# A change to a kernel

A Trainium2 kernel in Tile for eight cores. Each change is traced through the code before it is run; then its result is given, and at the end why.

## The reference

~~~python
import numpy as np
import jax
import jax.numpy as jnp
def _softmax(x, axis=-1):
    return jax.nn.softmax(x, axis=axis)
def _gelu(x):
    return jax.nn.gelu(x, approximate=True)
def _silu(x):
    return jax.nn.silu(x)
def _sigmoid(x):
    return jax.nn.sigmoid(x)
def _layernorm(x, axis=-1, eps=1e-05):
    m = jnp.mean(x, axis=axis, keepdims=True)
    v = jnp.var(x, axis=axis, keepdims=True)
    return (x - m) / jnp.sqrt(v + eps)
def _scatter_add(tgt, idx, src, axis=0):
    return tgt.at[idx].add(src)
def _segment_sum(src, seg, n):
    return jax.ops.segment_sum(src, seg, n)
kernel_name = 'mk_recurrent_d1_jaxref_r4_cca3bb'
def setup_float32(seed: int=0):
    np.random.seed(seed)
    _w = jnp.asarray
    def _L0_attn_setup():
        import jax, jax.numpy as jnp
        import numpy as np
        BATCH, SEQ, D_MODEL, N_HEADS, D_HEAD = (2, 512, 512, 16, 128)
        ATTN_SCALE = np.sqrt(D_HEAD).astype(np.float32)
        IGNORE = jnp.float32(-100000.0)
        key = jax.random.key(0)
        ks = jax.random.split(key, 5)
        init = 1.0 / np.sqrt(D_MODEL)
        return {'x': jax.random.normal(ks[0], (BATCH, SEQ, D_MODEL), jnp.float32), 'W_Q': jax.random.normal(ks[1], (N_HEADS, D_MODEL, D_HEAD), jnp.float32) * init, 'W_K': jax.random.normal(ks[2], (N_HEADS, D_MODEL, D_HEAD), jnp.float32) * init, 'W_V': jax.random.normal(ks[3], (N_HEADS, D_MODEL, D_HEAD), jnp.float32) * init, 'W_O': jax.random.normal(ks[4], (N_HEADS, D_HEAD, D_MODEL), jnp.float32) * init, 'b_Q': jnp.zeros((N_HEADS, D_HEAD), jnp.float32), 'b_K': jnp.zeros((N_HEADS, D_HEAD), jnp.float32), 'b_V': jnp.zeros((N_HEADS, D_HEAD), jnp.float32), 'b_O': jnp.zeros((D_MODEL,), jnp.float32)}
    _L0_attn_in = _L0_attn_setup()
    def _L0_ffn_setup():
        import jax, jax.numpy as jnp
        import numpy as np
        HIDDEN = 512
        INTER = 1408
        B, S = (2, 512)
        def _ternary(key, shape):
            return jax.random.randint(key, shape, -1, 2).astype(jnp.float32)
        key = jax.random.key(0)
        ks = jax.random.split(key, 7)
        x = jax.random.normal(ks[0], (B, S, HIDDEN), dtype=jnp.float32)
        gate_w = _ternary(ks[1], (INTER, HIDDEN))
        up_w = _ternary(ks[2], (INTER, HIDDEN))
        down_w = _ternary(ks[3], (HIDDEN, INTER))
        gate_s = jax.random.uniform(ks[4], (INTER,), minval=0.01, maxval=0.1, dtype=jnp.float32)
        up_s = jax.random.uniform(ks[5], (INTER,), minval=0.01, maxval=0.1, dtype=jnp.float32)
        down_s = jax.random.uniform(ks[6], (HIDDEN,), minval=0.01, maxval=0.1, dtype=jnp.float32)
        return {'x': x, 'gate_w': gate_w, 'up_w': up_w, 'down_w': down_w, 'gate_s': gate_s, 'up_s': up_s, 'down_s': down_s}
    _L0_ffn_in = _L0_ffn_setup()
    _d = {'L0_attn_x': _L0_attn_in['x'], 'L0_attn_W_Q': _L0_attn_in['W_Q'], 'L0_attn_W_K': _L0_attn_in['W_K'], 'L0_attn_W_V': _L0_attn_in['W_V'], 'L0_attn_W_O': _L0_attn_in['W_O'], 'L0_attn_b_Q': _L0_attn_in['b_Q'], 'L0_attn_b_K': _L0_attn_in['b_K'], 'L0_attn_b_V': _L0_attn_in['b_V'], 'L0_attn_b_O': _L0_attn_in['b_O'], 'L0_ffn_gate_w': _L0_ffn_in['gate_w'], 'L0_ffn_up_w': _L0_ffn_in['up_w'], 'L0_ffn_down_w': _L0_ffn_in['down_w'], 'L0_ffn_gate_s': _L0_ffn_in['gate_s'], 'L0_ffn_up_s': _L0_ffn_in['up_s'], 'L0_ffn_down_s': _L0_ffn_in['down_s']}
    _x0 = _d['L0_attn_x']
    _d['L0_attn_x'] = jax.random.normal(jax.random.fold_in(jax.random.key(0), 1), (4, 512, 512), dtype=_x0.dtype)
    del _x0
    return _d
def reference_float32(L0_attn_x, L0_attn_W_Q, L0_attn_W_K, L0_attn_W_V, L0_attn_W_O, L0_attn_b_Q, L0_attn_b_K, L0_attn_b_V, L0_attn_b_O, L0_ffn_gate_w, L0_ffn_up_w, L0_ffn_down_w, L0_ffn_gate_s, L0_ffn_up_s, L0_ffn_down_s):
    def _L0_attn_ref(x, W_Q, W_K, W_V, W_O, b_Q, b_K, b_V, b_O):
        import jax, jax.numpy as jnp
        import numpy as np
        BATCH, SEQ, D_MODEL, N_HEADS, D_HEAD = (2, 512, 512, 16, 128)
        ATTN_SCALE = np.sqrt(D_HEAD).astype(np.float32)
        IGNORE = jnp.float32(-100000.0)
        q = jnp.einsum('bpd,hde->bphe', x, W_Q) + b_Q
        k = jnp.einsum('bpd,hde->bphe', x, W_K) + b_K
        v = jnp.einsum('bpd,hde->bphe', x, W_V) + b_V
        scores = jnp.einsum('bqhe,bkhe->bhqk', q, k) / ATTN_SCALE
        S = x.shape[1]
        causal = jnp.tril(jnp.ones((S, S), bool))
        scores = jnp.where(causal, scores, IGNORE)
        attn = jax.nn.softmax(scores, axis=-1)
        z = jnp.einsum('bkhe,bhqk->bqhe', v, attn)
        out = jnp.einsum('bqhe,hed->bqd', z, W_O) + b_O
        return out
    def _L0_ffn_ref(x, gate_w, up_w, down_w, gate_s, up_s, down_s):
        import jax, jax.numpy as jnp
        import numpy as np
        HIDDEN = 512
        INTER = 1408
        B, S = (2, 512)
        def _ternary(key, shape):
            return jax.random.randint(key, shape, -1, 2).astype(jnp.float32)
        b, s, h = x.shape
        xf = x.reshape(b * s, h)
        g = jnp.einsum('th,ih->ti', xf, gate_w) * gate_s
        u = jnp.einsum('th,ih->ti', xf, up_w) * up_s
        hdn = jax.nn.silu(g) * u
        out = jnp.einsum('ti,hi->th', hdn, down_w) * down_s
        return out.reshape(b, s, -1)
    x = L0_attn_x
    xn = _layernorm(x, axis=-1)
    s = _L0_attn_ref(xn, L0_attn_W_Q, L0_attn_W_K, L0_attn_W_V, L0_attn_W_O, L0_attn_b_Q, L0_attn_b_K, L0_attn_b_V, L0_attn_b_O)
    g = _silu(_L0_ffn_ref(xn, L0_ffn_gate_w, L0_ffn_up_w, L0_ffn_down_w, L0_ffn_gate_s, L0_ffn_up_s, L0_ffn_down_s))
    x = x + s * g
    return x
_drawn_inputs = setup_float32
def setup_float32(seed=0):
    import zlib
    import numpy as np
    out = dict(_drawn_inputs(seed))
    spreads = {'L0_attn_b_Q': (0.0, 0.315),
     'L0_attn_b_K': (0.0, 0.8),
     'L0_attn_b_V': (0.0, 0.1),
     'L0_attn_b_O': (0.0, 0.1)}
    factors = {}
    for name, (base, spread) in spreads.items():
        noise = np.random.default_rng([zlib.crc32(name.encode()), seed]).standard_normal(out[name].shape)
        drawn = base * np.exp(spread * noise) if base else spread * noise
        out[name] = jnp.asarray(drawn.astype(out[name].dtype))
    for name, factor in factors.items():
        out[name] = (out[name] * factor).astype(out[name].dtype)
    return out
def setup_inputs():
    return {k: jnp.asarray(v).astype(jnp.bfloat16) for k, v in setup_float32(0).items()}
def reference(**inputs):
    out = reference_float32(**{k: v.astype(jnp.float32) for k, v in inputs.items()})
    return jax.tree.map(lambda v: v.astype(jnp.bfloat16), out)
~~~

## The kernel

This version passes the check below.

~~~python
import math
import concourse.bass as bass
import concourse.libnrt as libnrt
from concourse import mybir
from concourse.masks import make_identity
from concourse.replica_groups import get_dma_mask_from_physical
AF = mybir.ActivationFunctionType
ALU = mybir.AluOpType
AX = mybir.AxisListType
ET = mybir.EngineType
BF = mybir.dt.bfloat16
F32 = mybir.dt.float32
ALL = ("core_a", "core_b", "hbm")
NH = 8
NI = 176
NC_I = 11
SC = 1.0 / math.sqrt(128.0)
LO, HI = 1e-25, 1e20
def input_shard_spec():
    return {
        "L0_attn_x": (("core_a", "core_b"), None, None),
        "L0_attn_W_Q": ("hbm", None, None),
        "L0_attn_W_K": ("hbm", None, None),
        "L0_attn_W_V": ("hbm", None, None),
        "L0_attn_W_O": ("hbm", None, None),
        "L0_attn_b_Q": ("hbm", None),
        "L0_attn_b_K": ("hbm", None),
        "L0_attn_b_V": ("hbm", None),
        "L0_ffn_gate_w": (ALL, None),
        "L0_ffn_up_w": (ALL, None),
        "L0_ffn_down_w": (ALL, None),
        "L0_ffn_gate_s": (ALL,),
        "L0_ffn_up_s": (ALL,),
        "L0_ffn_down_s": (ALL,),
    }
def _target(arm, r):
    node = arm.pa.node_id
    lg = arm.logical - arm.logical % 8 + r
    pa = libnrt.PhysicalAddress.from_phys(libnrt.logical_to_physical_core_id(lg, node), node)
    return pa, get_dma_mask_from_physical(arm.pa.phys, pa.phys)
def _nbits(m):
    return bin(m).count("1")
def kernel(tc, ins, outs):
    nc = tc.nc
    I = {k[3:]: v for k, v in ins.items()}
    out = outs[0]
    x = I["attn_x"]
    with tc.sbuf_pool(name="const", bufs=1) as cp, tc.sbuf_pool(name="work", bufs=3) as wp, \
            tc.psum_pool(name="ps", bufs=2) as pp:
        x_sb = cp.tile([128, 4, 512], BF, name="x_sb")
        xm = cp.tile([128, 2, 512], BF, name="xm")
        vec = cp.tile([16, 128], BF, name="vec")
        gw = cp.tile([88, 2, 512], BF, name="gw")
        uw = cp.tile([88, 2, 512], BF, name="uw")
        raw = cp.tile([128, 2, 4, 176], BF, name="raw")
        gub = cp.tile([128, 2, 176], BF, name="gub")
        dw = cp.tile([64, 1408], BF, name="dw")
        fsc = cp.tile([64, 1], BF, name="fsc")
        fsf = cp.tile([64, 1], F32, name="fsf")
        WQ = cp.tile([128, NH, 512], BF, name="WQ")
        WK = cp.tile([128, NH, 512], BF, name="WK")
        WV = cp.tile([128, NH, 512], BF, name="WV")
        WO = cp.tile([128, NH, 512], BF, name="WO")
        bO = cp.tile([128, 512], BF, name="bO")
        mine = cp.tile([128, 2112], BF, name="mine")
        every = cp.tile([128, 8, 2112], BF, name="every")
        xn = cp.tile([128, 4, 512], BF, name="xn")
        xnT = cp.tile([128, 4, 512], BF, name="xnT")
        xnTm = cp.tile([128, 4, 256], BF, name="xnTm")
        bVb = cp.tile([128, NH, 128], BF, name="bVb")
        acc = cp.tile([128, 4, 512], F32, name="acc")
        sp = cp.tile([128, 4, 512], BF, name="sp")
        srecv = cp.tile([128, 2, 512], BF, name="srecv")
        stot = cp.tile([128, 2, 512], BF, name="stot")
        yg = cp.tile([128, 2, 512], BF, name="yg")
        gr = cp.tile([128, 8, 2, 512], BF, name="gr")
        for t, eng in ((0, nc.sync), (1, nc.scalar), (3, nc.sync), (2, nc.sync)):
            eng.dma_start(out=x_sb[:, t, :], in_=x[0, 128 * t:128 * t + 128, :])
        for w, wname in ((gw, "ffn_gate_w"), (uw, "ffn_up_w")):
            nc.sync.dma_start(out=w[:], in_=I[wname].rearrange("(a p) d -> p a d", a=2))
        def wload(dst, name, lo, hi):
            nc.sync.dma_start(out=dst[:, lo:hi, :],
                              in_=I[name][lo:hi].rearrange("h (p c) e -> p h (c e)", p=128))
        for lo, hi in ((0, 1), (1, 2), (2, 4), (4, 6), (6, 7), (7, 8)):
            wload(WQ, "attn_W_Q", lo, hi)
            wload(WK, "attn_W_K", lo, hi)
            wload(WV, "attn_W_V", lo, hi)
            if lo == 0:
                for k, bname in enumerate(("attn_b_Q", "attn_b_K")):
                    nc.sync.dma_start(out=vec[8 * k:8 * k + 8, :], in_=I[bname][:, :])
                nc.sync.dma_start(out=bVb[:], in_=I["attn_b_V"].rearrange("(o h) e -> o h e", o=1).broadcast_to([128, NH, 128]))
                for k, sname in enumerate(("ffn_gate_s", "ffn_up_s")):
                    nc.sync.dma_start(out=gub[:, k, :],
                                      in_=I[sname].rearrange("(o i) -> o i", o=1).broadcast_to([128, 176]))
            if lo == 1:
                nc.sync.dma_start(out=dw[:], in_=I["ffn_down_w"][:, :])
            if lo in (0, 1, 2, 6):
                lo, hi = (4, 8) if lo == 6 else (lo, hi)
                nc.sync.dma_start(out=WO[:, lo:hi, :], in_=I["attn_W_O"][lo:hi].rearrange("h e d -> e h d"))
        nc.sync.dma_start(out=bO[:], in_=I["attn_b_O"].rearrange("(o d) -> o d", o=1).broadcast_to([128, 512]))
        warm = cp.tile([128, 128], BF, name="warm")
        nc.vector.memset(warm[:], 0.0)
        tiny = cp.tile([128, 1], F32, name="tiny")
        nc.vector.memset(tiny[:], 1.0)
        mhalf = cp.tile([128, 1], F32, name="mhalf")
        nc.vector.memset(mhalf[:], -0.5)
        ident = cp.tile([128, 128], BF, name="ident")
        mv = cp.tile([128, 4, 2], F32, name="mv")
        rstd = cp.tile([128, 4], F32, name="rstd")
        ve = cp.tile([128, 1], F32, name="ve")
        nmean = cp.tile([128, 1], F32, name="nmean")
        bcol = cp.tile([128, 16], F32, name="bcol")
        stt = cp.tile([128, 3, 9], F32, name="stt")
        scr = cp.tile([128, 512], BF, name="scr")
        etiny = cp.tile([128, 2], F32, name="etiny")
        def warmup(n):
            pwm = pp.tile([128, 128], F32, name="z", bufs=1)
            for _ in range(n):
                nc.tensor.matmul(pwm[:], warm[:], warm[:], start=True, stop=True)
        def bn(t):
            nc.vector.bn_stats(stt[:, t, 0:6], x_sb[:, t, :])
        def aggr(t):
            nc.vector.bn_aggr(mv[:, t, :], stt[:, t, :])
        def rsq(t):
            var = mv[:, t, 1:2]
            if t == 3:
                nc.gpsimd.tensor_scalar(out=ve[:], in0=var, scalar1=1e-5, scalar2=None, op0=ALU.add)
                var = ve[:]
            nc.gpsimd.tensor_tensor(out=rstd[:, t:t + 1], in0=var, in1=mhalf[:], op=ALU.pow)
        def apply(t):
            nc.vector.tensor_scalar(out=xn[:, t, :], in0=x_sb[:, t, :], scalar1=mv[:, t, 0:1],
                                    scalar2=rstd[:, t:t + 1], op0=ALU.subtract, op1=ALU.mult)
        def act_mean(t):
            nc.scalar.activation(scr[:], x_sb[:, t, :], AF.Copy, scale=1.0 / 512, accum_out=mv[:, t, 0:1])
            nc.scalar.mul(nmean[:], mv[:, t, 0:1], -1.0 / math.sqrt(512.0))
        def act_var(t):
            nc.scalar.activation(scr[:], x_sb[:, t, :], AF.Square, bias=nmean[:], scale=1.0 / math.sqrt(512.0),
                                 accum_out=mv[:, t, 1:2])
        pxs = {}
        def xtr(t):
            px = pxs[t] = (pp.tile([128, 4, 128], BF, name="pt") if t in (0, 3) else
                           pp.tile([128, 4, 128], BF, name="z", bufs=1))
            xv = xn[:, t, :].rearrange("p (d c) -> p d c", c=4)
            for c in range(4):
                nc.tensor.transpose(px[:, c, :], xv[:, :, c], ident[:])
        def xev(t, eng):
            if t == 0:
                for c in (0, 2):
                    nc.scalar.copy(out=xnT[:, c:c + 2, 0:128], in_=pxs[t][:, c:c + 2, :])
                return
            (nc.vector.tensor_copy if eng == "v" else nc.scalar.copy)(out=xnT[:, :, 128 * t:128 * t + 128], in_=pxs[t][:])
        p0 = {}
        def proj0(t):
            lo, hi = 128 * t, 128 * t + 128
            for nm, W, cs in ((("q", WQ, (0, 1)), ("k", WK, (0, 1)), ("q", WQ, (2, 3)), ("k", WK, (2, 3)), ("v", WV, range(4)))
                              if t == 0 else (("q", WQ, range(4)), ("k", WK, range(4)), ("v", WV, range(4)))):
                if nm not in p0:
                    p0[nm] = pp.tile([128, 512], F32, name="s", bufs=3)
                for c in cs:
                    w, xx = W[:, 0, 128 * c:128 * c + 128], xnT[:, c, lo:hi]
                    if nm == "v":
                        w, xx = xx, w
                    nc.tensor.matmul(p0[nm][:, lo:hi], w, xx, start=c == 0, stop=c == 3)
        pgu = [pp.tile([128, 4, 256], BF, name="pj") for _ in range(2)]
        def gu_tr(k, a):
            wv = (gw, uw)[k][:, a, :].rearrange("p (d c) -> p d c", c=4)
            for c in range(4):
                nc.tensor.transpose(pgu[k][:, c, 88 * a:88 * a + 88], wv[:, :, c], ident[0:88, 0:88])
        def gu_ev(k):
            nc.scalar.copy(out=raw[:, k, :, :], in_=pgu[k][:, :, 0:176])
        def gu_scale(k):
            nc.gpsimd.tensor_tensor(out=mine[:, 704 * k:704 * k + 704].rearrange("p (c i) -> p c i", c=4),
                                    in0=raw[:, k, :, :], in1=gub[:, k, :].unsqueeze(1).broadcast_to([128, 4, 176]),
                                    op=ALU.mult)
        with tc.manual_schedule(engines={ET.PE, ET.DVE, ET.Activation, ET.Pool}):
            nc.scalar.activation(etiny[:, 0:1], tiny[:], AF.Exp)
            nc.vector.memset(stt[:, :, 6:8], 0.0)
            nc.vector.memset(stt[:, :, 8:9], 512 * 1e-5)
            make_identity(nc, ident[:])
            cap = cp.tile([128, 128], BF, name="cap")
            nc.gpsimd.memset(cap[:], 3e38)
            nc.gpsimd.affine_select(out=cap[:], in_=cap[:], pattern=[[1, 128]], compare_op=ALU.is_ge, fill=0.0,
                                    base=0, channel_multiplier=-1)
            warmup(36)
            act_mean(3)
            bn(0)
            aggr(0)
            rsq(0)
            bn(1)
            aggr(1)
            rsq(1)
            apply(0)
            act_var(3)
            rsq(3)
            gu_tr(0, 0)
            xtr(0)
            xev(0, "a")
            gu_tr(0, 1)
            gu_tr(1, 0)
            gu_tr(1, 1)
            apply(1)
            bn(2)
            aggr(2)
            rsq(2)
            mask = cp.tile([128, 512], BF, name="mask")
            nc.gpsimd.memset(mask[:], 0.0)
            nc.gpsimd.affine_select(out=mask[:, 384:512], in_=mask[:, 384:512], pattern=[[-1, 128]],
                                    compare_op=ALU.is_ge, fill=1e30, base=0, channel_multiplier=1)
            pid_p = nc.gpsimd.partition_id()
            half_p = pid_p % 2
            nc.gpsimd.dma_start(out=fsc[:], in_=I["ffn_down_s"].rearrange("(p a) -> p a", a=1))
            nc.gpsimd.dma_start(out=xm[:], in_=x[0, bass.ds(half_p * 256, 256), :].rearrange("(t p) d -> p t d", p=128))
            xtr(1)
            proj0(0)
            xev(1, "a")
            apply(3)
            xtr(3)
            proj0(1)
            xev(3, "a")
            gu_ev(0)
            gu_ev(1)
            apply(2)
            xtr(2)
            pv = pp.tile([128, 16], BF, name="pt")
            nc.tensor.transpose(pv[:], vec[:], ident[0:16, 0:16])
            xev(2, "v")
            proj0(3)
            nc.vector.tensor_scalar(out=bcol[:, 0:8], in0=pv[:, 0:8], scalar1=SC, scalar2=None, op0=ALU.mult)
            nc.vector.tensor_copy(out=bcol[:, 8:16], in_=pv[:, 8:16])
            proj0(2)
        def ffn_scale():
            gu_scale(0)
            gu_scale(1)
            nc.gpsimd.tensor_copy(out=fsf[:], in_=fsc[:])
            dv = dw[:].rearrange("p (r i) -> p r i", r=8)
            for lo, hi, i0, i1 in ((0, 1024, 0, 128), (1024, 1408, 128, 176)):
                nc.gpsimd.tensor_scalar(out=ds_[:, lo:hi].rearrange("p (r i) -> p r i", r=8), in0=dv[:, :, i0:i1],
                                        scalar1=fsf[:], scalar2=None, op0=ALU.mult)
        def ffn_down():
            pw = pp.tile([128, NC_I, 64], BF, name="pt")
            for c in range(NC_I):
                nc.tensor.transpose(pw[:, c, :], ds_[:, 128 * c:128 * c + 128], ident[0:64, 0:64])
            nc.scalar.copy(out=mine[:, 1408:2112].rearrange("p (c h) -> p c h", c=NC_I), in_=pw[:])
        ds_ = cp.tile([64, 1408], BF, name="ds_")
        ffn_scale()
        with tc.collective(replica_groups=[list(range(8))], shared_outs=[every[:], srecv[:], gr[:]], sems=5) as cc:
            sW, sS, sA, sB, sC = cc.sems
            ev = every
            left = cp.tile([128, 2, 4, 384], BF, name="left")
            ones = cp.tile([128, 1], BF, name="ones")
            nc.gpsimd.memset(ones[:], 1.0)
            ri = cp.tile([128, 4 * NH], F32, name="ri")
            TOFF = (0, 512, 896, 1152)
            st_ = {h: {} for h in range(NH)}
            def proj_q(h):
                pq = pp.tile([128, 512], F32, name="pj")
                for c in range(4):
                    nc.tensor.matmul(pq[:], WQ[:, h, 128 * c:128 * c + 128], xnT[:, c, :], start=c == 0, stop=c == 3)
                return pq
            def evac_q(h, pq):
                QT = wp.tile([128, 512], BF, name="QT")
                nc.scalar.activation(QT[:], pq[:], AF.Identity, bias=bcol[:, h:h + 1], scale=SC)
                st_[h]["QT"] = QT
            def proj_k(h):
                pk = pp.tile([128, 512], F32, name="pj")
                for c in range(4):
                    nc.tensor.matmul(pk[:], WK[:, h, 128 * c:128 * c + 128], xnT[:, c, :], start=c == 0, stop=c == 3)
                evac_k(h, pk)
            def evac_k(h, pk):
                KT = wp.tile([128, 512], BF, name="KT")
                nc.scalar.activation(KT[:], pk[:], AF.Identity, bias=bcol[:, 8 + h:9 + h])
                st_[h]["KT"] = KT
            def proj_v(h):
                pvv = pp.tile([128, 4, 128], F32, name="pj")
                for t in range(4):
                    for c in range(4):
                        nc.tensor.matmul(pvv[:, t, :], xnT[:, c, 128 * t:128 * t + 128],
                                         WV[:, h, 128 * c:128 * c + 128], start=c == 0, stop=c == 3)
                evac_v(h, pvv[:])
            def evac_v(h, pvv):
                V = st_[h]["V"] = wp.tile([128, 4, 128], BF, name="V")
                nc.vector.tensor_tensor(out=V[:], in0=pvv, in1=bVb[:, h, :].unsqueeze(1).broadcast_to([128, 4, 128]), op=ALU.add)
            def scores(h, js):
                d = st_[h]
                if "PT" not in d:
                    d["PT"] = wp.tile([128, 1280], BF, name="PT", bufs=2)
                PT = d["PT"]
                o0, o1 = TOFF[js[0]], TOFF[js[-1]] + 512 - 128 * js[-1]
                ps = pp.tile([128, 512], F32, name="s", bufs=3)
                for j in js:
                    n = 512 - 128 * j
                    o = TOFF[j] - o0
                    nc.tensor.matmul(ps[:, o:o + n], d["KT"][:, 128 * j:128 * j + 128], d["QT"][:, 128 * j:512],
                                     start=True, stop=True)
                nc.scalar.activation(PT[:, o0:o1], ps[:, 0:o1 - o0], AF.Exp)
                for j in js:
                    nc.vector.tensor_tensor(out=PT[:, TOFF[j]:TOFF[j] + 128], in0=PT[:, TOFF[j]:TOFF[j] + 128],
                                            in1=cap[:], op=ALU.min)
            def sums(h, eng=nc.gpsimd):
                PT = st_[h]["PT"]
                sm = st_[h]["sm"] = wp.tile([128, 384], BF, name="sm", bufs=2)
                eng.tensor_tensor(out=sm[:], in0=PT[:, 128:512], in1=PT[:, 512:896], op=ALU.add)
                eng.tensor_tensor(out=sm[:, 128:384], in0=sm[:, 128:384], in1=PT[:, 896:1152], op=ALU.add)
                eng.tensor_tensor(out=sm[:, 256:384], in0=sm[:, 256:384], in1=PT[:, 1152:1280], op=ALU.add)
            def rowsum(h):
                pr = pp.tile([128, 4], F32, name="pt") if h < NH - 1 else pp.tile([128, 4], F32, name="s", bufs=3)
                for i in range(4):
                    src = st_[h]["sm"][:, 128 * i - 128:128 * i] if i else st_[h]["PT"][:, 0:128]
                    nc.tensor.matmul(pr[:, i:i + 1], src, ones[:], start=True, stop=True)
                nc.vector.reciprocal(ri[:, 4 * h:4 * h + 4], pr[:])
            def pvmm(h):
                d = st_[h]
                pz = pp.tile([128, 512], F32, name="z", bufs=1)
                for j in range(4):
                    n = 512 - 128 * j
                    nc.tensor.matmul(pz[:, 128 * j:512], d["V"][:, j, :], d["PT"][:, TOFF[j]:TOFF[j] + n],
                                     start=j == 0, stop=j == 3)
                d["zT"] = wp.tile([128, 512], BF, name="zT", bufs=2)
                nc.scalar.copy(out=d["zT"][:], in_=pz[:])
            def w_o(h, ts, r=None, tag="pt", aside=False):
                for t in ts:
                    pw = pp.tile([128, 512], F32, name=tag, bufs=None if tag == "pt" else 1)
                    nc.tensor.matmul(pw[:], st_[h]["zT"][:, 128 * t:128 * t + 128], WO[:, h, :], start=True, stop=True)
                    dst = (sp if h == NH - 1 else acc)[:, t, :]
                    sc = 1.0 if r is None else r[:, 4 * h + t:4 * h + t + 1]
                    if aside:
                        tmp = wp.tile([128, 512], F32, name="tmp", bufs=2)
                        nc.scalar.activation(tmp[:], pw[:], AF.Copy, scale=sc)
                        nc.gpsimd.tensor_tensor(out=dst, in0=tmp[:], in1=acc[:, t, :], op=ALU.add)
                    elif h == 0:
                        nc.vector.tensor_scalar(out=dst, in0=pw[:], scalar1=sc, scalar2=None, op0=ALU.mult)
                    else:
                        nc.vector.scalar_tensor_tensor(out=dst, in0=pw[:], scalar=sc, in1=acc[:, t, :], op0=ALU.mult, op1=ALU.add)
            def safe_attention():
                POFF = (0, 128, 384, 768)
                QT, KT, P, PT, V, zT = (cp.tile(sh, BF, name="safe_" + nm) for nm, sh in (
                    ("QT", [128, 512]), ("KT", [128, 512]), ("P", [128, 1280]), ("PT", [128, 1280]),
                    ("V", [128, 4, 128]), ("zT", [128, 512])))
                mn, rs, rc = (cp.tile([128, 4], F32, name="safe_" + nm) for nm in ("mn", "rs", "rc"))
                nc.vector.memset(acc[:], 0.0)
                with tc.For_i(0, NH, 1) as h:
                    wq, wk, wv, wo, bv = (w[:, bass.ds(h, 1), :].rearrange("p o e -> p (o e)") for w in (WQ, WK, WV, WO, bVb))
                    bq, bk = bcol[:, bass.ds(h, 1)], bcol[:, bass.ds(h + 8, 1)]
                    for dst, w, bias, sc in ((QT, wq, bq, SC), (KT, wk, bk, 1.0)):
                        pq = pp.tile([128, 512], F32, name="pj")
                        for c in range(4):
                            nc.tensor.matmul(pq[:], w[:, 128 * c:128 * c + 128], xnT[:, c, :], start=c == 0, stop=c == 3)
                        nc.scalar.activation(dst[:], pq[:], AF.Identity, bias=bias, scale=sc)
                    pvv = pp.tile([128, 4, 128], F32, name="pj")
                    for t in range(4):
                        for c in range(4):
                            nc.tensor.matmul(pvv[:, t, :], xnT[:, c, 128 * t:128 * t + 128], wv[:, 128 * c:128 * c + 128],
                                             start=c == 0, stop=c == 3)
                    nc.vector.tensor_tensor(out=V[:], in0=pvv[:], in1=bv.unsqueeze(1).broadcast_to([128, 4, 128]), op=ALU.add)
                    for i in range(4):
                        n = 128 * (i + 1)
                        ps = pp.tile([128, 512], F32, name="s", bufs=3)
                        nc.tensor.matmul(ps[:, :n], QT[:, 128 * i:128 * i + 128], KT[:, :n], start=True, stop=True)
                        nc.vector.scalar_tensor_tensor(out=ps[:, :n], in0=ps[:, :n], scalar=-1.0, in1=mask[:, 512 - n:512],
                                                       op0=ALU.mult, op1=ALU.add)
                        nc.vector.tensor_reduce(out=mn[:, i:i + 1], in_=ps[:, :n], op=ALU.min, axis=AX.X)
                        nc.scalar.activation(P[:, POFF[i]:POFF[i] + n], ps[:, :n], AF.Exp, bias=mn[:, i:i + 1], scale=-1.0,
                                             accum_out=rs[:, i:i + 1])
                    nc.vector.reciprocal(rc[:], rs[:])
                    for i in range(4):
                        n = 128 * (i + 1)
                        nc.vector.tensor_scalar(out=P[:, POFF[i]:POFF[i] + n], in0=P[:, POFF[i]:POFF[i] + n],
                                                scalar1=rc[:, i:i + 1], scalar2=None, op0=ALU.mult)
                    for js in ((0, 1), (2, 3)):
                        o0, o1 = TOFF[js[0]], TOFF[js[-1]] + 512 - 128 * js[-1]
                        pa = pp.tile([128, 1024], BF, name="pt")
                        for j in js:
                            for i in range(j, 4):
                                o = TOFF[j] - o0 + 128 * (i - j)
                                nc.tensor.transpose(pa[:, o:o + 128], P[:, POFF[i] + 128 * j:POFF[i] + 128 * j + 128], ident[:])
                        nc.vector.tensor_copy(out=PT[:, o0:o1], in_=pa[:, 0:o1 - o0])
                    pz = pp.tile([128, 512], F32, name="s", bufs=3)
                    for j in range(4):
                        nc.tensor.matmul(pz[:, 128 * j:512], V[:, j, :], PT[:, TOFF[j]:TOFF[j] + 512 - 128 * j],
                                         start=j == 0, stop=j == 3)
                    nc.scalar.copy(out=zT[:], in_=pz[:])
                    for t in range(4):
                        pw = pp.tile([128, 512], F32, name="pt")
                        nc.tensor.matmul(pw[:], zT[:, 128 * t:128 * t + 128], wo, start=True, stop=True)
                        nc.vector.tensor_tensor(out=acc[:, t, :], in0=pw[:], in1=acc[:, t, :], op=ALU.add)
                nc.vector.tensor_copy(out=sp[:], in_=acc[:])
                nc.scalar.activation(etiny[:, 1:2], tiny[:], AF.Silu)
            ok = cp.tile([128, 2, 4 * NH], F32, name="ok")
            okb = cp.tile([128, 1], BF, name="okb")
            flag = cp.tile([1, 1], mybir.dt.int32, name="flag")
            def check_a():
                nc.vector.tensor_scalar(out=ok[:, 0, :], in0=ri[:], scalar1=LO, scalar2=None, op0=ALU.is_ge)
                nc.vector.scalar_tensor_tensor(out=ok[:, 1, :], in0=ri[:], scalar=HI, in1=ok[:, 0, :], op0=ALU.is_le, op1=ALU.mult)
                nc.vector.tensor_reduce(out=okb[:], in_=ok[:, 1, :], op=ALU.min, axis=AX.X)
            def check_b():
                pf = pp.tile([1, 1], F32, name="pt")
                nc.tensor.matmul(pf[:], okb[:], ones[:], start=True, stop=True)
                nc.vector.tensor_scalar(out=flag[:], in0=pf[:], scalar1=127.5, scalar2=None, op0=ALU.is_lt)
                return flag
            with tc.manual_schedule(engines={ET.PE, ET.DVE, ET.Activation}):
                evac_q(0, p0["q"])
                evac_k(0, p0["k"])
                evac_v(0, p0["v"][:].rearrange("p (t e) -> p t e", t=4))
                evac_q(1, proj_q(1))
                scores(0, (0,))
                scores(0, (1,))
                proj_k(1)
                scores(0, (2, 3))
                proj_v(1)
            sums(0, nc.vector)
            for h in range(1, NH - 1):
                scores(h, (0,))
                scores(h, (1,))
                if h > 1:
                    w_o(h - 2, (2,), ri)
                evac_q(h + 1, proj_q(h + 1))
                scores(h, (2, 3))
                sums(h)
                if h > 1:
                    w_o(h - 2, (3,), ri)
                pvmm(h - 1)
                proj_k(h + 1)
                rowsum(h - 1)
                if h == 2:
                    ffn_down()
                    nW = cc.remote_dma_broadcast_einops(every[:], mine[:], remote_sem=sW, repeat="R p f -> S p R f")
                w_o(h - 1, (0,), ri)
                proj_v(h + 1)
                w_o(h - 1, (1,), ri)
                if h == 5:
                    cc.wait_inc(sW, nW, acquire=[every[:]])
                    nc.gpsimd.tensor_copy(out=xnTm[:], in_=xnT[:, :, bass.ds(half_p * 256, 256)])
                    for k in range(2):
                        for q in range(4):
                            o = 704 * k + 176 * q + 128
                            nc.gpsimd.tensor_copy(out=left[:, k, q, :].rearrange("p (r j) -> p r j", r=8), in_=ev[:, :, o:o + 48])
            hds = [cp.tile([128, NC_I, 128], BF, name=f"hd{t}") for t in range(2)]
            def gu_mm(tt, g, k):
                tk = slice(128 * tt, 128 * tt + 128)
                cs = range(4 * g, min(4 * g + 4, NC_I))
                pd = pp.tile([128, 512], F32, name="s", bufs=3) if k == 0 else \
                    pp.tile([128, 512], F32, name="pj" if tt == 0 else "pt")
                for n, c in enumerate(cs):
                    for q in range(4):
                        wt = (ev[:, c, 704 * k + 176 * q:704 * k + 176 * q + 128] if c < 8
                              else left[:, k, q, 128 * (c - 8):128 * (c - 7)])
                        nc.tensor.matmul(pd[:, 128 * n:128 * n + 128], wt, xnTm[:, q, tk], start=q == 0, stop=q == 3)
                return pd
            def gu_act(tt, g, pg):
                w = 128 * min(4, NC_I - 4 * g)
                sg = wp.tile([128, 512], BF, name="sg")
                nc.scalar.activation(sg[:, :w], pg[:, :w], AF.Silu)
                return sg
            def gu_mul(tt, g, pu, sg):
                n = min(4, NC_I - 4 * g)
                nc.vector.tensor_tensor(out=hds[tt][:, 4 * g:4 * g + n, :].rearrange("p c t -> p (c t)"), in0=pu[:, :128 * n],
                                        in1=sg[:, :128 * n], op=ALU.mult)
            def gate_up(tt, g):
                pg, pu = gu_mm(tt, g, 0), gu_mm(tt, g, 1)
                gu_mul(tt, g, pu, gu_act(tt, g, pg))
            PIECES = (((0, 512),), ((0, 256), (256, 512)))
            SEMS = ((sA,), (sB, sC))
            def dn_mm(tt, c0, c1, pdn, cs=range(NC_I)):
                for c in cs:
                    nc.tensor.matmul(pdn[:, :c1 - c0], hds[tt][:, c, :],
                                     ev[:, c0 // 64:c1 // 64, 1408 + 64 * c:1408 + 64 * c + 64],
                                     start=c == 0, stop=c == NC_I - 1)
            def dn_ev(tt, c0, c1, pdn):
                w = c1 - c0
                gg = wp.tile([128, 512], BF, name="gg")
                nc.scalar.activation(gg[:, :w], pdn[:, :w], AF.Silu)
                nc.vector.tensor_tensor(out=yg[:, tt, c0:c1], in0=gg[:, :w], in1=stot[:, tt, c0:c1], op=ALU.mult)
                nc.vector.tensor_tensor(out=gr[:, 0, tt, c0:c1], in0=yg[:, tt, c0:c1], in1=xm[:, tt, c0:c1], op=ALU.add)
            def send(tt):
                ov = out.rearrange("b (s t p) d -> t p (b s) d", s=2, t=2)[tt]
                for arm in tc.SwitchCoreId([ET.Pool, ET.SP], n=128):
                    me = arm.logical % 8
                    if not me and tt:
                        for c0, c1 in PIECES[tt]:
                            nc.sync.dma_start(out=ov[:, 0, c0:c1], in_=gr[:, 0, tt, c0:c1])
                    for (c0, c1), sem in zip(PIECES[tt], SEMS[tt]):
                        if me:
                            pa, m = _target(arm, 0)
                            cc.remote_dma_fused([bass.RemoteDMATransfer(
                                dma_engine_mask=m, srcs=[yg[:, tt, c0:c1], xm[:, tt, c0:c1]],
                                dsts=[bass.Dst(gr[:, me, tt, c0:c1], rid=pa.rid, pnc=pa.pnc, write_sem=sem.sem)], alu_op=1)])
                        else:
                            yo = gr[:, tt:, tt, c0:c1]
                            tot = 0
                            for r in range(1, 8):
                                pa, _ = _target(arm, r)
                                tot += _nbits(get_dma_mask_from_physical(pa.phys, arm.pa.phys))
                            cc.wait_inc(sem, tot, acquire=[yo])
                            nc.sync.dma_start(out=ov[:, tt:, c0:c1], in_=yo)
            L = NH - 1
            with tc.manual_schedule(engines={ET.PE, ET.DVE, ET.Activation}):
                scores(L, (0,))
                scores(L, (1,))
                w_o(L - 2, (2,), ri)
                pg0 = gu_mm(0, 0, 0)
                scores(L, (2, 3))
                sums(L)
                w_o(L - 2, (3,), ri)
                pvmm(L - 1)
                rowsum(L - 1)
                nc.scalar.activation(etiny[:, 1:2], ri[:, 4 * L - 1:4 * L], AF.Silu)
                pu0 = gu_mm(0, 0, 1)
                w_o(L - 1, (0,), ri)
                sg0 = gu_act(0, 0, pg0)
                pvmm(L)
                w_o(L - 1, (1,), ri)
                rowsum(L)
                check_a()
                pg1 = gu_mm(0, 1, 0)
                w_o(L - 1, (2,), ri)
                w_o(L - 1, (3,), ri, "z", True)
                sg1 = gu_act(0, 1, pg1)
                flag = check_b()
                gu_mul(0, 0, pu0, sg0)
                pu1 = gu_mm(0, 1, 1)
                w_o(L, (2,), ri)
                w_o(L, (0,), ri, "z", True)
                pg2 = gu_mm(0, 2, 0)
                sg2 = gu_act(0, 2, pg2)
                w_o(L, (3,), ri)
                w_o(L, (1,), ri, "pt", True)
                gu_mul(0, 1, pu1, sg1)
                pu2 = gu_mm(0, 2, 1)
                gu_mul(0, 2, pu2, sg2)
                bad = nc.values_load(flag[:], min_val=0, max_val=1,
                                     skip_runtime_bounds_check_because="flag is the result of a comparison")
                pd0 = pp.tile([128, 512], F32, name="z", bufs=1)
                with tc.If(bad == 1, preferred_fallthrough_block=False) as branch:
                    safe_attention()
                    dn_mm(0, 0, 512, pd0)
                with branch.Else():
                    dn_mm(0, 0, 512, pd0)
            spb = cp.tile([128, 2, 512], BF, name="spb")
            for arm in tc.SwitchCoreId([ET.Pool], n=128):
                me = arm.logical % 8
                pa, m = _target(arm, me ^ 1)
                oh = 1 - (me & 1)
                cc.remote_dma(srecv[:], sp[:, 2 * oh:2 * oh + 2, :], remote_sem=sS, pid=pa.pnc, routing_id=pa.rid,
                              dma_engine_mask=m)
                cc.wait_inc(sS, _nbits(m), acquire=[srecv[:]])
            for t in range(2):
                own = sp[:, bass.ds(half_p * 2 + t, 1), :].rearrange("p t d -> p (t d)")
                nc.gpsimd.tensor_tensor(out=spb[:, t, :], in0=own, in1=bO[:], op=ALU.add)
            nc.vector.tensor_tensor(out=stot[:], in0=spb[:], in1=srecv[:], op=ALU.add)
            dn_ev(0, 0, 512, pd0)
            send(0)
            with tc.manual_schedule(engines={ET.PE, ET.DVE, ET.Activation}):
                for g in range(3):
                    gate_up(1, g)
                pds = [pp.tile([128, 512], F32, name="pj") if k % 2 else pp.tile([128, 512], F32, name="s", bufs=3) for k in range(4)]
                for k, cs in ((0, range(8)), (1, range(6)), (0, range(8, NC_I)), (1, range(6, NC_I))):
                    dn_mm(1, 128 * k, 128 * k + 128, pds[k], cs)
                    if cs[-1] == NC_I - 1:
                        dn_ev(1, 128 * k, 128 * k + 128, pds[k])
                for k in range(2, 4):
                    dn_mm(1, 128 * k, 128 * k + 128, pds[k])
                    dn_ev(1, 128 * k, 128 * k + 128, pds[k])
            send(1)
~~~

## The check

Each version is built for the chip and then run in the instruction-level simulator with its race detector on. The run must end, and the outputs must be finite and agree with the reference within bounds. A version can fail by a data race, a semaphore race, a deadlock, NaN or inf, wrong values, a read of memory that it has not written, or a refusal by the build. The simulator fills memory that was never written with NaN and refuses most reads of bytes that still belong to an earlier tile. Tile gives a tile its slot at its first write; tiles of one tag take their slots in the order in which the code first writes them, while other ready work may be reordered; a deadlock over slots is found when the kernel is built.

## Change 1, to the kernel above

~~~diff
--- before.py
+++ after.py
@@ -49,7 +49,8 @@
             tc.psum_pool(name="ps", bufs=2) as pp:
         x_sb = cp.tile([128, 4, 512], BF, name="x_sb")
         xm = cp.tile([128, 2, 512], BF, name="xm")
-        vec = cp.tile([16, 128], BF, name="vec")
+        zpad = cp.tile([128, 1536], BF, name="zpad")
+        vec, ds_ = zpad[:, 0:128], zpad[:, 128:1536]
         gw = cp.tile([88, 2, 512], BF, name="gw")
         uw = cp.tile([88, 2, 512], BF, name="uw")
         raw = cp.tile([128, 2, 4, 176], BF, name="raw")
@@ -74,6 +75,7 @@
         stot = cp.tile([128, 2, 512], BF, name="stot")
         yg = cp.tile([128, 2, 512], BF, name="yg")
         gr = cp.tile([128, 8, 2, 512], BF, name="gr")
+        nc.vector.memset(zpad[:], 0.0)
         for t, eng in ((0, nc.sync), (1, nc.scalar), (3, nc.sync), (2, nc.sync)):
             eng.dma_start(out=x_sb[:, t, :], in_=x[0, 128 * t:128 * t + 128, :])
         for w, wname in ((gw, "ffn_gate_w"), (uw, "ffn_up_w")):
@@ -100,8 +102,6 @@
         nc.sync.dma_start(out=bO[:], in_=I["attn_b_O"].rearrange("(o d) -> o d", o=1).broadcast_to([128, 512]))
         warm = cp.tile([128, 128], BF, name="warm")
         nc.vector.memset(warm[:], 0.0)
-        tiny = cp.tile([128, 1], F32, name="tiny")
-        nc.vector.memset(tiny[:], 1.0)
         mhalf = cp.tile([128, 1], F32, name="mhalf")
         nc.vector.memset(mhalf[:], -0.5)
         ident = cp.tile([128, 128], BF, name="ident")
@@ -173,7 +173,7 @@
                                     in0=raw[:, k, :, :], in1=gub[:, k, :].unsqueeze(1).broadcast_to([128, 4, 176]),
                                     op=ALU.mult)
         with tc.manual_schedule(engines={ET.PE, ET.DVE, ET.Activation, ET.Pool}):
-            nc.scalar.activation(etiny[:, 0:1], tiny[:], AF.Exp)
+            nc.scalar.activation(etiny[:, 0:1], mhalf[:], AF.Exp)
             nc.vector.memset(stt[:, :, 6:8], 0.0)
             nc.vector.memset(stt[:, :, 8:9], 512 * 1e-5)
             make_identity(nc, ident[:])
@@ -222,7 +222,7 @@
             apply(2)
             xtr(2)
             pv = pp.tile([128, 16], BF, name="pt")
-            nc.tensor.transpose(pv[:], vec[:], ident[0:16, 0:16])
+            nc.tensor.transpose(pv[:], vec, ident[:, 0:16])
             xev(2, "v")
             proj0(3)
             nc.vector.tensor_scalar(out=bcol[:, 0:8], in0=pv[:, 0:8], scalar1=SC, scalar2=None, op0=ALU.mult)
@@ -234,20 +234,19 @@
             nc.gpsimd.tensor_copy(out=fsf[:], in_=fsc[:])
             dv = dw[:].rearrange("p (r i) -> p r i", r=8)
             for lo, hi, i0, i1 in ((0, 1024, 0, 128), (1024, 1408, 128, 176)):
-                nc.gpsimd.tensor_scalar(out=ds_[:, lo:hi].rearrange("p (r i) -> p r i", r=8), in0=dv[:, :, i0:i1],
+                nc.gpsimd.tensor_scalar(out=ds_[0:64, lo:hi].rearrange("p (r i) -> p r i", r=8), in0=dv[:, :, i0:i1],
                                         scalar1=fsf[:], scalar2=None, op0=ALU.mult)
         def ffn_down():
             pw = pp.tile([128, NC_I, 64], BF, name="pt")
             for c in range(NC_I):
-                nc.tensor.transpose(pw[:, c, :], ds_[:, 128 * c:128 * c + 128], ident[0:64, 0:64])
+                nc.tensor.transpose(pw[:, c, :], ds_[:, 128 * c:128 * c + 128], ident[:, 0:64])
             nc.scalar.copy(out=mine[:, 1408:2112].rearrange("p (c h) -> p c h", c=NC_I), in_=pw[:])
-        ds_ = cp.tile([64, 1408], BF, name="ds_")
         ffn_scale()
         with tc.collective(replica_groups=[list(range(8))], shared_outs=[every[:], srecv[:], gr[:]], sems=5) as cc:
             sW, sS, sA, sB, sC = cc.sems
             ev = every
             left = cp.tile([128, 2, 4, 384], BF, name="left")
-            ones = cp.tile([128, 1], BF, name="ones")
+            ones = cp.tile([128, 128], BF, name="ones")
             nc.gpsimd.memset(ones[:], 1.0)
             ri = cp.tile([128, 4 * NH], F32, name="ri")
             TOFF = (0, 512, 896, 1152)
@@ -306,7 +305,7 @@
                 pr = pp.tile([128, 4], F32, name="pt") if h < NH - 1 else pp.tile([128, 4], F32, name="s", bufs=3)
                 for i in range(4):
                     src = st_[h]["sm"][:, 128 * i - 128:128 * i] if i else st_[h]["PT"][:, 0:128]
-                    nc.tensor.matmul(pr[:, i:i + 1], src, ones[:], start=True, stop=True)
+                    nc.tensor.matmul(pr[:, i:i + 1], src, ones[:, 0:1], start=True, stop=True)
                 nc.vector.reciprocal(ri[:, 4 * h:4 * h + 4], pr[:])
             def pvmm(h):
                 d = st_[h]
@@ -384,7 +383,7 @@
                         nc.tensor.matmul(pw[:], zT[:, 128 * t:128 * t + 128], wo, start=True, stop=True)
                         nc.vector.tensor_tensor(out=acc[:, t, :], in0=pw[:], in1=acc[:, t, :], op=ALU.add)
                 nc.vector.tensor_copy(out=sp[:], in_=acc[:])
-                nc.scalar.activation(etiny[:, 1:2], tiny[:], AF.Silu)
+                nc.scalar.activation(etiny[:, 1:2], mhalf[:], AF.Silu)
             ok = cp.tile([128, 2, 4 * NH], F32, name="ok")
             okb = cp.tile([128, 1], BF, name="okb")
             flag = cp.tile([1, 1], mybir.dt.int32, name="flag")
@@ -393,9 +392,9 @@
                 nc.vector.scalar_tensor_tensor(out=ok[:, 1, :], in0=ri[:], scalar=HI, in1=ok[:, 0, :], op0=ALU.is_le, op1=ALU.mult)
                 nc.vector.tensor_reduce(out=okb[:], in_=ok[:, 1, :], op=ALU.min, axis=AX.X)
             def check_b():
-                pf = pp.tile([1, 1], F32, name="pt")
-                nc.tensor.matmul(pf[:], okb[:], ones[:], start=True, stop=True)
-                nc.vector.tensor_scalar(out=flag[:], in0=pf[:], scalar1=127.5, scalar2=None, op0=ALU.is_lt)
+                pf = pp.tile([128, 1], F32, name="pt")
+                nc.tensor.matmul(pf[:], ones[:], okb[:], start=True, stop=True)
+                nc.vector.tensor_scalar(out=flag[:], in0=pf[0:1, :], scalar1=127.5, scalar2=None, op0=ALU.is_lt)
                 return flag
             with tc.manual_schedule(engines={ET.PE, ET.DVE, ET.Activation}):
                 evac_q(0, p0["q"])
@@ -515,9 +514,9 @@
                 w_o(L - 1, (2,), ri)
                 w_o(L - 1, (3,), ri, "z", True)
                 sg1 = gu_act(0, 1, pg1)
-                flag = check_b()
                 gu_mul(0, 0, pu0, sg0)
                 pu1 = gu_mm(0, 1, 1)
+                flag = check_b()
                 w_o(L, (2,), ri)
                 w_o(L, (0,), ri, "z", True)
                 pg2 = gu_mm(0, 2, 0)
~~~

### Trace

1. Hunks in order.
   - `vec` ([16,128]) becomes `zpad[:, 0:128]` of a new [128,1536] BF tile. `ds_` becomes `zpad[:, 128:1536]`.
   - `nc.vector.memset(zpad[:], 0.0)` is added before the first DMA.
   - `tiny` and its memset go. The two dummy activations read `mhalf` instead.
   - The `pv` transpose takes `vec` (128 rows) and `ident[:, 0:16]`.
   - `ffn_scale` writes `ds_[0:64, lo:hi]`. `ffn_down` transposes all 128 rows of `ds_` against `ident[:, 0:64]`. The old `ds_` tile line goes.
   - `ones` grows to [128,128], and `rowsum` uses `ones[:, 0:1]`.
   - `check_b`: `pf` becomes [128,1] in tag `pt`, with `ones[:]` stationary and `okb[:]` moving. The compare reads `pf[0:1, :]`.
   - The call of `check_b` moves behind `gu_mul(0, 0, pu0, sg0)` and `pu1 = gu_mm(0, 1, 1)`.

2. Bytes of `zpad`. The width is 128 + 1408 = 1536 elements, 3072 B per partition. The old tiles held 256 + 2816 = 3072 B per partition, and a tile with fewer partitions reserves its bytes on all 128. The growth is therefore only `ones`, about 224 B, less the removed `tiny`. No space sum is needed.

3. Slices of `zpad` taken before its first write: does `vec` or `ds_` miss the slot? Both are access patterns on the tile, and `zpad[:]` is first written by the memset before any consumer is issued. The region `ds_[:, 128*c:128*c+128]` at c = 10 ends at column 1408 of the slice, column 1536 of `zpad`, which is exactly the end. `ds_[0:64, lo:hi]` runs over 0:1024 and 1024:1408. All are in bounds.

4. Writers of `vec`. The memset writes rows 0–127. `vec[8 * k:8 * k + 8, :]` with k = 0, 1 then writes rows 0–7 and 8–15 by DMA on the sync queue. The DMA and the memset overlap, a write after a write across engines. Tile tracks such pairs by the tile's access history and inserts the wait, since the memset comes first in the code. Could the memset be held behind the manual block, leaving the DMA stuck? It has no input and stands before that block, as the memset of `warm` does. Nothing it needs comes later, so there is no cycle. Closed.

5. The `pv` transpose. Operands: stationary `vec` [K=128, M=128], moving `ident[:, 0:16]` [K=128, N=16], output `pv` [128,16]. The Trainium skill's page on TensorE gives a transpose as out = in.T @ identity, so out[m, n] = sum over p of vec[p, m] * ident[p, n] = vec[n, m] for n < 16. Rows 16–127 meet zeros of the identity and are themselves zero, so no NaN enters. `ident` is fully written by `make_identity(nc, ident[:])` earlier in the block. `bcol` still reads columns 0:8 and 8:16, for b_Q and b_K.

6. Is a rectangular identity legal in transpose mode? Inner dimension 128 agrees on both sides, the output shape [128,16] equals M by N, and all dtypes are BF. Output runs are 16 elements, even and 4-byte aligned, so the pairwise write of a 2-byte transpose lands each element in its place. The Trainium skill does not say that the identity must be square. A shape check inside `transpose` that compares the output with the whole of `in_` transposed ([128,128] against [128,16]) cannot be excluded from the printed lines; it stays as a residual risk of a refusal.

7. `ffn_down`. For c = 0, 5 and 10 the output is `pw[:, c, :]`, 64 BF at byte 128*c; the last ends at 11*128 = 1408 B, inside one 2 KiB bank. The stationary operand is 128 rows. Rows 0–63 come from the two `nc.gpsimd.tensor_scalar` writes, and rows 64–127 hold zeros from the memset. The columns read, 0–1407 of `ds_`, are all written in rows 0–63: the first write covers 8*128 = 1024, the second 8*48 = 384. Result: out[m, n] = ds_[n, m] for n < 64, as before. The 64 rows of Pool output start at partition 0, as do `dv` and `fsf`. The Pool write follows the DVE memset through Tile's dependency, and the PE read follows both. `dw` stays a 64-partition tile matching `ds_[0:64]`. The name `ds_` is now bound before both closures are called. Closed.

8. Removing `tiny`. The other reader, in `safe_attention`, is also renamed, so no reader of `tiny` is left. `mhalf` is memset to -0.5 before the block: exp(-0.5) and silu(-0.5) are finite, and `etiny` feeds nothing. `mhalf` is [128,1] F32, matching `etiny[:, 0:1]`. Closed.

9. `ones`. `nc.gpsimd.memset(ones[:], 1.0)` covers 128 columns. `rowsum` takes column 0, [128,1] moving as before, so `pr[:, i:i + 1]` is unchanged.

10. `check_b`. pf[m, 0] = sum over p of ones[p, m] * okb[p, 0]: every row holds the count of good partitions, exact in fp32 up to 128. Row 0 is the same number that the old [1,1] product gave. 128 < 127.5 is false, so flag = 0 when all are good. The compare input `pf[0:1, :]` and output `flag[:]` are both [1,1] at partition 0. `ones` [128,128] is a legal stationary operand and `pf` takes 4 B of a bank.

11. Moved call: does the PSUM tag order close a cycle? Tag `pt`, two slots. Around the change the first writes run `w_o(L-1,(0,))`, `(1,)`, `(2,)`, then `pf`, then `w_o(L,(2,))`; between the old and new place stand only `gu_mul` (no PSUM allocation) and `pu1` (tag `pj`, since tt = 0, k = 1). The sequence within `pt` is therefore unchanged. `pf` takes the slot of `w_o(L-1,(1,))`, freed by a DVE instruction before `gu_mul(0,0)`.

12. `pj`, two slots: `proj_k(7)`, `proj_v(7)`, `pu0`, `pu1`, `pu2`. `pu1` reuses the slot of `proj_v(7)`, freed by `evac_v(7)` on DVE before this block. `pu2` reuses that of `pu0`, freed by `gu_mul(0, 0, ...)`, which precedes it on DVE and needs only `pu0` and `sg0`, both issued earlier. With PE order pu1, pf, w_o(L,2), and DVE order gu_mul(0,0), flag compare, w_o(L,2), each wait points backwards. The `z` tile of `w_o(L-1,(3,))` is drained by ScalarE and does not depend on `pf`. No cycle.

13. `flag` is still written before `bad = nc.values_load(flag[:], ...)`, which stands after `gu_mul(0, 2, pu2, sg2)`. `okb` comes from `check_a`, earlier on DVE. No collective, semaphore or remote send is touched: `mine[:, 1408:2112]` is written by the same copy before the broadcast.

14. Weighing. No changed read lacks a writer, values are equal term by term, and slot orders are kept. The riskiest new access is the transpose over rows 64–127 of `ds_` and 16–127 of `vec`, closed by `nc.vector.memset(zpad[:], 0.0)`. What remains is the chance of a builder rule on the rectangular identity. The forecast is that the version passes.

Verdict before the run: it passes the check (chance of passing: 77 in 100).

### Result

The version passed the check.

## Why change 1 passed

A near version gave wrong values:

~~~text
AssertionError: relative error 8.037708e-02 > 2e-2
assert 0.08037708052761444 < 0.02
~~~

From that version to this one:

~~~diff
--- before.py
+++ after.py
@@ -76,4 +76,5 @@
         yg = cp.tile([128, 2, 512], BF, name="yg")
         gr = cp.tile([128, 8, 2, 512], BF, name="gr")
+        nc.vector.memset(zpad[:], 0.0)
         for t, eng in ((0, nc.sync), (1, nc.scalar), (3, nc.sync), (2, nc.sync)):
             eng.dma_start(out=x_sb[:, t, :], in_=x[0, 128 * t:128 * t + 128, :])
@@ -102,5 +103,4 @@
         warm = cp.tile([128, 128], BF, name="warm")
         nc.vector.memset(warm[:], 0.0)
-        nc.vector.memset(zpad[:], 0.0)
         mhalf = cp.tile([128, 1], F32, name="mhalf")
         nc.vector.memset(mhalf[:], -0.5)
~~~

The place most easily broken is the memset of `zpad`, which now holds the bytes of `vec`. In the passing version `nc.vector.memset(zpad[:], 0.0)` stands before every DMA. The b_Q and b_K loads, `nc.sync.dma_start(out=vec[8 * k:8 * k + 8, :], ...)`, come later in the code, so Tile orders them behind the memset, and rows 0–15 end up holding the biases over a zero background.

In the near version the memset stood after `nc.vector.memset(warm[:], 0.0)`, behind those loads. Tile follows code order for two writes of the same bytes, so the zeros came last and wiped both biases. `pv`, and from it `bcol`, then held zeros, and `evac_q` and `evac_k` added none. Nothing raced and everything stayed finite, which fits the reported relative error of 8.04e-02 against 2e-2. The assertion names no buffer, but the two versions differ only in where that line stands. `ds_` was unharmed either way, because `ffn_scale` writes it after both places.

The rule, that Tile tracks write-after-write dependencies in the order of the code, comes from Tile's dependency tracking; the message shows only the wrong values. The widened transposes keep the old sums, since the added rows are zero on both sides; row 0 of `pf` is the same sum over `okb` as before, with the two operands exchanged.

On a chip. No chip run of this version is shown, and a pass in the simulator leaves that open.

The trace in hindsight. Step 4 decided it: it finds the memset and the bias DMA writing the same rows and notes that "the memset comes first in the code". It did not say what the opposite order would do, and step 14 credits the line only with covering the unused rows.

Step 12 holds on a recount: in the list `proj_k(7)`, `proj_v(7)`, `pu0`, `pu1`, `pu2` over two slots, `pu0` takes the slot of `proj_k(7)` and `pu1` that of `proj_v(7)`, as stated. 

Step 6 left a guess open, whether the builder accepts a rectangular identity; the pass settles that it builds.

To carry over. When a memset is added to a buffer that a DMA fills in part, check that it stands before that DMA in the code: Tile keeps the written order, so a late memset erases the data without any race.
